# A change to a kernel

A Trainium2 kernel in raw Bass. Each change is traced through the code before it is run; then its result is given, and at the end why.

## The inputs

The reference program's inputs, by name, type and shape:

~~~text
L0_attn_hidden_states: float32 [4, 1024, 256]
L0_attn_cons_vec: float32 [16]
L0_attn_Wq: float32 [256, 256]
L0_attn_bq: float32 [256]
L0_attn_Wk: float32 [256, 256]
L0_attn_bk: float32 [256]
L0_attn_Wv: float32 [256, 256]
L0_attn_bv: float32 [256]
L0_attn_cg_W: float32 [256, 16]
L0_attn_cg_b: float32 [16]
L0_attn_am_W: float32 [16, 16]
L0_attn_am_b: float32 [16]
L0_attn_ca_Win: float32 [256, 768]
L0_attn_ca_bin: float32 [768]
L0_attn_ca_Wout: float32 [256, 256]
L0_attn_ca_bout: float32 [256]
L0_attn_mc_Win: float32 [256, 768]
L0_attn_mc_bin: float32 [768]
L0_attn_mc_Wout: float32 [256, 256]
L0_attn_mc_bout: float32 [256]
L0_attn_Wo: float32 [256, 256]
L0_attn_bo: float32 [256]
L0_ffn_router_w: float32 [256, 8]
L0_ffn_router_b: float32 [8]
L0_ffn_we_gate: float32 [8, 256, 256]
L0_ffn_we_up: float32 [8, 256, 256]
L0_ffn_we_down: float32 [8, 256, 256]
L1_attn_Wq: float32 [256, 256]
L1_attn_Wk: float32 [256, 256]
L1_attn_Wv: float32 [256, 256]
L1_attn_Wo: float32 [256, 256]
L1_attn_alpha_raw: float32 [1, 16, 1, 1]
L1_attn_beta_raw: float32 [1, 16, 1, 1]
L1_ffn_gate_w: float32 [16, 256]
L1_ffn_Wg: float32 [16, 1024, 256]
L1_ffn_Wu: float32 [16, 1024, 256]
L1_ffn_Wd: float32 [16, 256, 1024]
L1_ffn_Sg: float32 [512, 256]
L1_ffn_Su: float32 [512, 256]
L1_ffn_Sd: float32 [256, 512]
~~~

## The kernel

This version passes the check below. Parts that the changes do not touch are left out, as marked.

~~~python
import concourse.bass as bass
from concourse import mybir
from contextlib import ExitStack
F32 = mybir.dt.float32
BF16 = mybir.dt.bfloat16
I32 = mybir.dt.int32
ALU = mybir.AluOpType
ACT = mybir.ActivationFunctionType
AX = mybir.AxisListType
P = 128
B, T, D = 4, 1024, 256
N = B * T
KD = D // P
CH = 512
NCH = N // CH
TT = CH // P
H16, HD16 = 16, 16
H64, HD64 = 4, 64
NT32 = N // P
NE8 = 8
# ... lines 21 to 29 left out
        self.sem, self.names, self.n, self.at = sem, list(names), len(names), 0
        self.index = {x: k for k, x in enumerate(self.names)}
    def start(self, eng):
        eng.sem_inc(self.sem, self.n)
    def value(self, i, name, back=0):
        return (i + (1 - back)) * self.n + (self.index[name] + 1)
    def wait(self, eng, i, name, back=0, alone=False):
# ... lines 37 to 47 left out
        self.at = (self.at + 1) % self.n
class Count:
    def __init__(self, sem):
        self.sem, self.base = sem, 0
    def wait(self, eng, value):
        eng.wait_ge(self.sem, self.base + value)
    def up(self, ins, by=1):
        return ins.then_inc(self.sem, by)
    def start(self, eng, by):
        eng.sem_inc(self.sem, by)
class Moves:
    def __init__(self, sem, n=1, credit=1):
        self.sem, self.n, self.credit = sem, n, credit
    def start(self, eng):
        eng.sem_inc(self.sem, 16 * self.n)
    def wait(self, eng, i, back=0):
# ... lines 64 to 68 left out
        self.sem, self.passed, self.at = sem, passed, 0
# ... lines 70 to 75 left out
    def wait(self, eng, name, alone=False):
# ... lines 77 to 81 left out
        self.nc, self.ctx, self.name = nc, ctx, name
        self.passed, self.lent, self.sems = scr["passed"], scr["lent"], []
    def sb(self, name, shape, dt=F32):
        return self.ctx.enter_context(self.nc.sbuf_tensor(f"{self.name}_{name}", shape, dt))
# ... lines 86 to 89 left out
    def sem(self, name):
        sem = self.lent["free"].pop(0) if self.lent["free"] else self.kept(name)
        self.sems.append(sem)
        return sem
# ... lines 94 to 98 left out
        numbers = sorted(x.num for x in self.sems)
# ... lines 100 to 109 left out
def rows(w):
    return w.rearrange("(k p) n -> p k n", p=P)
def column(v):
    return v.rearrange("(k p) -> p k", p=P)
# ... lines 114 to 117 left out
def load_all(eng, pairs, sem):
    for dst, src in pairs:
        eng.dma_start(dst, src, allow_slow_non_contiguous=True).then_inc(sem, 16)
    return 16 * len(pairs)
def fill_identity(nc, pool, ident, made, before=0):
# ... lines 123 to 128 left out
    for c, part in enumerate(parts):
        steps.done(nc.vector.tensor_copy(part, last), (*job, "part", c))
# ... lines 131 to 142 left out
def project_hidden(nc, io, scr):
    with ExitStack() as ctx:
        st = Stage(nc, ctx, "proj", scr)
        T_KINDS = ("mod", "q", "k", "q2", "k2")
        PARTS = {"q": 3, "k": 3}
        WHOLE = ("q2", "k2")
        w = {x: st.sb("w_" + x, [P, KD, D]) for x in T_KINDS}
        wv = st.sb("wv", [P, KD, 2 * D])
        bias = {x: st.sb("b_" + x, [P, KD]) for x in (*PARTS, *WHOLE)}
# ... lines 152 to 158 left out
        part = {x: st.sb(x + "_part", [P, KD, n, CH], BF16) for x, n in PARTS.items()}
# ... lines 160 to 172 left out
        act_s = st.steps("act", [x for x in jobs if x[1] in on_act])
        dve_s = st.steps("dve", dve_names)
# ... lines 175 to 178 left out
        s_w, s_modps, s_modb = st.sem("weights"), st.sem("modps"), st.sem("modb")
        block = st.block()
        ca, cab = io["L0_attn_ca_Win"], io["L0_attn_ca_bin"]
        weights = [(w["q"][:], rows(io["L0_attn_Wq"])), (w["k"][:], rows(io["L0_attn_Wk"])), (w["mod"][:], rows(io["cg_W16"])),
# ... lines 183 to 192 left out
        def _(sp):
# ... lines 194 to 196 left out
            with sp.Fori(0, NCH // 2) as i:
                for j in range(2):
                    here = slice(j * CH, (j + 1) * CH)
# ... lines 200 to 214 left out
        def _(pe):
            pe.wait_ge(s_w, 16 * len(weights))
# ... lines 217 to 235 left out
        def _(act):
            act.wait_ge(s_modb, 2)
            act_s.start(act)
            with act.Fori(0, NCH // 2) as i:
                for n, job in enumerate(jobs):
# ... lines 241 to 247 left out
                    elif kind in WHOLE:
                        if m == 0:
                            stored[kind, j].wait(act, i, back=1)
                        ins = nc.scalar.activation(whole[kind][j][:, m, :], bank[n % BANKS][:], ACT.Identity,
                                                   bias=bias[kind][:, m:m + 1])
                    else:
                        dve_s.wait(act, i, split_names((1 - j, kind, m), PARTS[kind])[-1], back=1 - j)
                        ins = nc.scalar.activation(full[kind][:, m, :], bank[n % BANKS][:], ACT.Identity,
                                                   bias=bias[kind][:, m:m + 1])
                    act_s.done(ins, job)
        @block.vector
        def _(dve):
            dve.wait_ge(s_w, 16 * len(weights))
# ... lines 261 to 267 left out
            with dve.Fori(0, NCH // 2) as i:
                for n, job in enumerate(jobs):
# ... lines 270 to 280 left out
                    elif kind == "v":
                        mm.wait(dve, i, job)
                        heads = lambda a: a.rearrange("p (h c) -> p h c", c=HD16)
# ... lines 284 to 296 left out
def quad_attention(nc, scr, name, parts_q, parts_k, v, out):
    GROUPS, KT, HALF, Q = H16, T // P, 2, 4
# ... lines 299 to 304 left out
    with ExitStack() as ctx:
        st = Stage(nc, ctx, name, scr)
        SLOTS, NPROBS, RING = 3, 4, 3
        qs = [st.sb(f"q{s}", [P, Q, T], BF16) for s in range(SLOTS)]
        ks = [st.sb(f"k{s}", [P, Q, T], BF16) for s in range(SLOTS)]
        vs = [st.sb(f"v{s}", [P, KT, Q, 32]) for s in range(SLOTS)]
        ident = st.sb("ident", [P, P], BF16)
# ... lines 312 to 323 left out
        s_made, s_set = st.sem("made"), st.sem("set")
        s_const = [st.sem(f"const{s}") for s in range(SLOTS)]
        s_load = [st.sem(f"load{s}") for s in range(SLOTS)]
# ... lines 327 to 334 left out
        NL = 25
# ... lines 336 to 338 left out
        for m in range(AHEAD):
            users += [("max", 4 * m + x) for x in range(4)] + [("turn", 0)] * (m == KT + 1)
# ... lines 341 to 343 left out
        bank_of = {x: n % RING for n, x in enumerate(users)}
# ... lines 345 to 360 stand in the diff
            def store(h):
                sp.wait_ge(s_res, h + 1)
                g = h // 2
                for j in range(Q):
                    sp.dma_start(out[g * 64 + j * HD16:g * 64 + (j + 1) * HD16, h % 2 * CH:(h % 2 + 1) * CH], res[h % 2][32 * j:32 * j + HD16, :])\
# ... lines 366 to 368 left out
            for g in range(GROUPS):
                store(2 * g)
                if g + SLOTS < GROUPS:
                    sp.wait_ge(s_val, (g + 1) * HALF * KT)
# ... lines 373 to 377 left out
        def _(pe):
# ... lines 379 to 382 left out
            def maxima(m, pair):
                g, h, half, x = split(m)
                s, t, keys = g % SLOTS, half * TT + x // 2, x % 2
                if m % 16 == 0 and pair == 0:
                    pe.wait_ge(s_load[s], (g // SLOTS + 1) * 16 * NL)
                for j in (2 * pair, 2 * pair + 1):
                    ring_free(("max", 4 * m + j))
                    nc.tensor.matmul(ring[bank_of["max", 4 * m + j]][:], qs[s][first(j), place(j), t * P:(t + 1) * P],
                                     ks[s][first(j), place(j), keys * CH:(keys + 1) * CH], start=True, stop=True).then_inc(s_max, 1)
# ... lines 392 to 439 left out
        def _(act):
# ... lines 441 to 445 left out
            def acc_out(h):
                act.wait_ge(s_val, (h + 1) * KT)
# ... lines 448 to 453 stand in the diff
                if t == 1 and h:
# ... lines 455 to 464 left out
        def _(dve):
# ... lines 466 to 474 left out
            def make_shift(h):
                dve.wait_ge(s_red, (h + 1) * 4 * KT)
                if h >= 2:
                    dve.wait_ge(s_turn, h - 1)
                to = shift[h % 2][:].rearrange("p t (e c) -> p t e c", e=2)[:, :, :, 32:36].rearrange("p t e (j c) -> p t e j c", c=2)
# ... lines 480 to 482 left out
                V.tensor_copy(to[:, :, :, :, 0], least[h % 2][:]).then_inc(s_low, 1)
                dve.wait_ge(s_low, 2 * h + 2)
                V.tensor_tensor(to[:, :, :, :, 1], least[h % 2][:], to[:, :, :, :, 0], ALU.subtract).then_inc(s_shift, 1)
# ... lines 486 to 504 left out
        def _(pool):
# ... lines 506 to 523 left out
            def place_shift(h):
                g, s, cols = h // 2, h // 2 % SLOTS, slice(h % 2 * CH, (h % 2 + 1) * CH)
                pool.wait_ge(s_copied, h + 1)
                for e, r in ((1, slice(32, 64)), (0, slice(96, 128))):
                    pool.dma_start(qs[s][r, 2 * e:2 * e + 2, cols], turned[h % 2][r, :].unsqueeze(1).broadcast_to([32, 2, CH])).then_inc(s_placed[h % 2], 16)
            place_shift(0)
            place_shift(1)
            for h in range(HALVES):
# ... lines 532 to 534 left out
                pool.dma_start(scr["sums"].rearrange("(j c) -> j c", c=CH), got[h % 2][HD16:P:32, :]).then_inc(s_gone, 16)
# ... lines 536 to 544 left out
                for j in range(Q):
                    pool.dma_start(inv[32 * j:32 * j + HD16, :], scr["turned"][j * CH:(j + 1) * CH].unsqueeze(0).broadcast_to([HD16, CH])).then_inc(s_inv, 16)
# ... lines 547 to 550 left out
def pair_attention(nc, scr, name, q, k, v, out):
    PAIRS, KT, HALF = B * 2, T // P, 2
# ... lines 553 to 556 left out
    heads = ((0, slice(0, 64)), (1, slice(64, 128)))
    with ExitStack() as ctx:
        st = Stage(nc, ctx, name, scr)
        SLOTS = 3
        qs = [st.sb(f"q{s}", [P, T]) for s in range(SLOTS)]
        ks = [st.sb(f"k{s}", [P, T]) for s in range(SLOTS)]
        vs = [st.sb(f"v{s}", [P, KT, P]) for s in range(SLOTS)]
        SPLITS = 2
        part = {x: [st.sb(f"{x}{s}", [P, T], BF16) for s in range(SPLITS)] for x in ("qh", "ql", "kh", "kl")}
        ident = st.sb("ident", [P, P], BF16)
# ... lines 567 to 579 left out
        maxima_at = lambda m: early[m % 3] if m < AHEAD else sm
# ... lines 581 to 586 stand in the diff
        s_sc, s_exp, s_val = st.sem("scored"), st.sem("exped"), st.sem("values_done")
        s_add, s_tot, s_sum = st.sem("probs_added"), st.sem("totalled"), st.sem("sums_out")
# ... lines 589 to 599 stand in the diff
        @block.sync
        def _(sp):
            for p in range(PAIRS):
# ... lines 603 to 610 stand in the diff
                        store(sp, g)
# ... lines 612 to 616 left out
        def _(pe):
# ... lines 618 to 624 stand in the diff
                elif m >= 3:
                    pe.wait_ge(s_red, m - 2)
                if m < AHEAD:
                    pairs = [(qs[s], ks[s])]
                else:
                    x = {y: part[y][p % SPLITS] for y in part}
# ... lines 631 to 648 left out
            def scores(u):
# ... lines 650 to 659 left out
                for a, r in heads:
                    last = nc.tensor.matmul(sc[u % 2][:, a, :], ones16[r, :], shiftT[g % 2][r, :], start=False, stop=True)
                last.then_inc(s_sc, 1)
            def values(u):
                p, g, h, t = unit(u)
# ... lines 665 to 670 stand in the diff
            def sum_keys(g):
                pe.wait_ge(s_add, (g + 1) * (KT - 1))
# ... lines 673 to 675 left out
                for a, r in heads:
# ... lines 677 to 698 left out
        def _(act):
            def place_shift(g):
                act.wait_ge(s_turn, g + 1)
                if g >= 2:
                    act.wait_ge(s_sc, (g - 1) * KT)
# ... lines 704 to 709 left out
            def acc_out(g):
                act.wait_ge(s_val, (g + 1) * KT)
# ... lines 712 to 714 left out
            def high_part(p, x, of):
# ... lines 716 to 718 left out
                nc.scalar.activation(part[x][p % SPLITS][:], of[p % SLOTS][:], ACT.Copy).then_inc(s_high, 1)
# ... lines 720 to 722 left out
            for u in range(UNITS):
# ... lines 724 to 730 left out
                if u >= NPROBS:
                    act.wait_ge(s_val, u - NPROBS + 1)
                    before = u - NPROBS
                    act.wait_ge(s_add, before // KT * (KT - 1) + max(before % KT, 1))
# ... lines 735 to 744 left out
        def _(dve):
# ... lines 746 to 755 left out
            def make_shift(g):
                dve.wait_ge(s_red, (g + 1) * KT)
                if g >= 2:
                    dve.wait_ge(s_turn, g - 1)
                to = shift[g % 2][:].rearrange("p t (a c) -> p t a c", a=2)
# ... lines 761 to 763 left out
                V.tensor_tensor(to[:, :, :, 1], least[g % 2][:], to[:, :, :, 0], ALU.subtract).then_inc(s_shift, 1)
# ... lines 765 to 771 left out
            def low_part(p, x, of, high, n):
                dve.wait_ge(s_high, 2 * p + n)
                V.tensor_tensor(part[x][p % SPLITS][:], of[p % SLOTS][:], part[high][p % SPLITS][:], ALU.subtract).then_inc(s_rest, 1)
# ... lines 775 to 798 left out
        def _(pool):
# ... lines 800 to 807 left out
            for u in range(UNITS):
# ... lines 809 to 814 left out
                elif t:
                    pool.wait_ge(s_add, g * (KT - 1) + t - 1)
# ... lines 817 to 820 left out
def mix_and_project(nc, io, scr):
    with ExitStack() as ctx:
        st = Stage(nc, ctx, "mix", scr)
        WHOLE = ("q", "k")
        w = {x: st.sb("w_" + x, [P, KD, D]) for x in ("mix", "q", "k", "v")}
        bias = {x: st.sb("b_" + x, [P, KD]) for x in ("mix", "q", "k")}
        bv, b_scaled = st.sb("bv", [P, D]), st.sb("b_scaled", [P, KD])
        plain = [st.sb(f"plain{j}", [P, KD, CH]) for j in range(2)]
        causal = [st.sb(f"causal{j}", [P, KD, CH]) for j in range(2)]
        share = st.sb("share", [P, KD, CH])
        mixed = [st.sb(f"mixed{j}", [P, KD, CH]) for j in range(2)]
# ... lines 832 to 841 left out
        act_s = st.steps("act", [x for x in jobs if x[1] != "v"])
        dve_s = st.steps("dve", dve_names)
        emptied = lambda job: dve_s if job[1] == "v" else act_s
# ... lines 845 to 860 stand in the diff
            with sp.Fori(0, B) as i:
                for j in range(2):
                    here = slice(j * CH, (j + 1) * CH)
                    dve_s.wait(sp, i, (j, "mix", KD - 1), alone=True)
                    stored["mix"].done(sp.dma_start(rows(scr["mixed"][bass.ds(i * D, D), here]), mixed[j][:]))
# ... lines 866 to 873 left out
        def _(pool):
            with pool.Fori(0, B) as i:
                for j in range(2):
                    here = slice(j * CH, (j + 1) * CH)
                    dve_s.wait(pool, i, (j, "mix", KD - 1), back=1)
                    loaded[j].done(pool.dma_start(causal[j][:], rows(scr["ctx2"][bass.ds(i * D, D), here])))
# ... lines 880 to 893 stand in the diff
                    for kd in range(KD):
                        if kind == "v":
                            lhs, rhs, out = mixed[j][:, kd, m * P:(m + 1) * P], w["v"][:, kd, :], bank[n % BANKS][:, 0:D]
                        else:
                            lhs, out = w[kind][:, kd, m * P:(m + 1) * P], bank[n % BANKS][:]
                            rhs = (causal if kind == "mix" else mixed)[j][:, kd, :]
                        last = nc.tensor.matmul(out, lhs, rhs, start=(kd == 0), stop=(kd == KD - 1))
# ... lines 901 to 908 stand in the diff
                    if kind == "v":
                        continue
                    mm.wait(act, i, job)
                    if kind == "mix":
                        dve_s.wait(act, i, (1 - j, "mix", m), back=1 - j)
# ... lines 914 to 927 stand in the diff
                    if kind == "mix":
# ... lines 929 to 933 left out
                        dve_s.done(nc.vector.scalar_tensor_tensor(mixed[j][:, m, :], plain[j][:, m, :], 1.0 - CAUSAL_W, share[:, m, :],
# ... lines 935 to 940 stand in the diff
def norm_names(j, tiles=TT):
    return [(j, "stats", t) for t in range(tiles)] + [(j, "aggr", t) for t in range(tiles)] + [(j, "eps"), (j, "inverse")]\
        + [(j, "normed", t) for t in range(tiles)]
def norm_start(nc, dve, dve_s, i, j, y, stats, mv, var, tiles=TT, summed=True):
# ... lines 945 to 953 left out
def norm_end(nc, dve, dve_s, act_s, i, j, y, mv, std, inv, out, tiles=TT):
# ... lines 955 to 960 left out
def meta_output(nc, io, scr):
    with ExitStack() as ctx:
        st = Stage(nc, ctx, "close", scr)
        w = {x: st.sb("w_" + x, [P, KD, D]) for x in ("mix", "out")}
        b_mix, b_scaled, b_out = st.sb("b_mix", [P, KD]), st.sb("b_scaled", [P, KD]), st.sb("b_out", [P, D])
        ident, wr = st.sb("ident", [P, P]), st.sb("wr", [P, KD, NE8])
        two = lambda n, s: [st.sb(f"{n}{j}", s) for j in range(2)]
        plain, meta, x, mixed = two("plain", [P, KD, CH]), two("meta", [P, KD, CH]), two("x", [P, TT, D]), two("mixed", [P, KD, CH])
# ... lines 969 to 988 left out
        mm, act_s, dve_s = order("mm", mm_names), order("act", act_names), order("dve", dve_names)
# ... lines 990 to 1015 stand in the diff
                    load(k + 2)
# ... lines 1017 to 1029 left out
                    pool_s.done(nc.gpsimd.tensor_tensor(xb[k % 2][:, t, :], x[k % 2][:, t, :], b_out[:], ALU.add), ("xb", k, t))
# ... lines 1031 to 1037 stand in the diff
                    for kd in range(KD):
                        last = nc.tensor.matmul(bank_mix[m][:], w["mix"][:, kd, m * P:(m + 1) * P], meta[k % 2][:, kd, :], start=(kd == 0), stop=(kd == KD - 1))
                    mm.done(last, ("mix", k, m))
            def route(k):
                act_s.wait(pe, ("turn", k, KD - 1))
                dve_s.wait(pe, ("summed", min(k + 1, NCH - 1), 0))
                for t in range(TT):
                    for kd in range(KD):
                        last = nc.tensor.matmul(bank_out[0][:, t * NE8:(t + 1) * NE8], newT[k % 2][:, kd, t * P:(t + 1) * P], wr[:, kd, :],
                                                start=(kd == 0), stop=(kd == KD - 1))
                mm.done(last, ("router", k))
            pe.wait_ge(s_mix, 32)
# ... lines 1050 to 1056 stand in the diff
                    if k:
# ... lines 1058 to 1060 left out
                    for kd in range(KD):
                        last = nc.tensor.matmul(bank_out[t][:, 0:D], mixed[k % 2][:, kd, t * P:(t + 1) * P], w["out"][:, kd, :], start=(kd == 0), stop=(kd == KD - 1))
# ... lines 1063 to 1076 left out
        def _(act):
# ... lines 1078 to 1087 left out
            act.wait_ge(s_b, 1)
# ... lines 1089 to 1103 left out
        def _(dve):
            V = nc.vector
            def mix(k):
                for m in range(KD):
                    act_s.wait(dve, ("mix", k, m))
                    if k >= 2:
                        mm.wait(dve, ("out", k - 2, TT - 1))
# ... lines 1111 to 1117 stand in the diff
                for t in range(TT):
# ... lines 1119 to 1133 left out
                    mm.wait(dve, ("turn", k - 2, KD - 1))
# ... lines 1135 to 1141 stand in the diff
        if bank_of(jobs[m]) == bank_of(jobs[n]):
            return jobs[m], 0
    return next(jobs[m] for m in range(len(jobs) - 1, -1, -1) if bank_of(jobs[m]) == bank_of(jobs[n])), 1
def routed_experts(nc, io, scr):
    E, W = NE8, 2 * D
    NONE = 3e38
    G8 = 16
# ... lines 1149 to 1155 stand in the diff
        logit, eq, rank, sel1, sel2, rest, place = (full(n) for n in ("logit", "eq", "rank", "sel1", "sel2", "rest", "place"))
# ... lines 1157 to 1160 left out
        cnt, tiles, begin = (st.sb(n, [P, E]) for n in ("cnt", "tiles", "begin"))
        end = [st.sb(f"end{k}", [P, E]) for k in range(4)]
# ... lines 1163 to 1173 left out
        g0, late, g1, free, to = slot("g0"), slot("late"), slot("g1"), slot("free"), slot("to")
# ... lines 1175 to 1181 left out
        pre = plan[:, 0:NT32 * E].rearrange("p (t e) -> p t e", e=E)
        slots = plan[:, NT32 * E:NT32 * E + 2 * NTILES].rearrange("p (v n) -> p v n", v=2)
# ... lines 1184 to 1190 stand in the diff
        s_sc = [st.kept(f"scattered{k}") for k in range(YB)]
        s_tx, s_xT, s_gu, s_sil, s_h = (st.sem(n) for n in ("x_turned", "xT_ready", "up_done", "silu_ready", "h_ready"))
        s_th, s_hT, s_d, s_y = (st.sem(n) for n in ("h_turned", "hT_ready", "down_done", "y_ready"))
        block = st.block()
# ... lines 1195 to 1201 stand in the diff
                sp.dma_start(wd[:, :, e, :], rows(io["L0_ffn_we_down"][e])).then_inc(s_w, 16)
# ... lines 1203 to 1206 left out
        def _(pool):
            G = nc.gpsimd
            iota = lambda out, pattern, base, mult: G.iota(out, pattern=pattern, base=base, channel_multiplier=mult, allow_small_or_imprecise_dtypes=True)
            iota(first[:], [[-1, E]], E, 0).then_inc(s_made, 1)
# ... lines 1211 to 1239 left out
        def _(pe):
# ... lines 1241 to 1285 left out
            pe.wait_ge(s_w, 16 * 3 * E)
# ... lines 1287 to 1330 left out
        def _(dve):
            V, tt = nc.vector, nc.vector.tensor_tensor
            n = [0]
            def step(ins):
                n[0] += 1
                ins.then_inc(c_, 1)
# ... lines 1337 to 1343 stand in the diff
            step(tt(eq[:], logit[:], wide(m1[:]), ALU.is_equal))
# ... lines 1345 to 1406 left out
            V.tensor_copy(to_i[:], to[:]).then_inc(s_idx, 1)
# ... lines 1408 to 1422 left out
def add_routed(nc, io, scr):
    with ExitStack() as ctx:
        st = Stage(nc, ctx, "blend", scr)
        ident, shares = st.sb("ident", [P, P]), st.sb("shares", [P, 2, NT32])
        two = lambda n, s: [st.sb(f"{n}{j}", s) for j in range(2)]
        x, ya, yb, part, y, new = (two(n, [P, TT, D]) for n in ("x", "ya", "yb", "part", "y", "new"))
# ... lines 1429 to 1439 left out
        mm, dve_s = order("mm", turns), order("dve", dve_names)
        act_s = order("act", [x_ for k in CHUNKS for x_ in [("sqrt", k)] + turns[KD * k:KD * (k + 1)]])
        s_in, s_made = st.sem("in"), st.sem("made")
# ... lines 1443 to 1446 left out
        def _(sp):
            def load(k):
                if k >= 2:
                    dve_s.wait(sp, ("summed", k - 2, TT - 1))
                for to, from_ in ((ya, scr["y2"][0:N]), (x, scr["x1"]), (yb, scr["y2"][N:2 * N])):
                    sp.dma_start(to[k % 2][:], tokens(from_, k)).then_inc(s_loaded[k % 2], 16)
# ... lines 1453 to 1486 left out
        def _(dve):
# ... lines 1488 to 1505 left out
            dve.wait_ge(s_in, 16)
# ... lines 1507 to 1519 left out
HH = 2
HP = H16 // HH
# ... lines 1522 to 1528 left out
def memory_projections(nc, io, scr):
# ... lines 1530 to 1534 left out
    with ExitStack() as ctx:
        st = Stage(nc, ctx, "mproj", scr)
        wk, wq, wv = (st.sb(x, [P, KD, D]) for x in ("wk", "wq", "wv"))
        ident = st.sb("ident", [P, P])
# ... lines 1539 to 1607 left out
        mm, act_s, dve_s = order("mm", jobs), order("act", act_names), order("dve", dve_names)
        pool_s = order("pool", [("masked", g, t) for g in range(G) for t in range(TILES)])
        s_w, s_wide, s_made, s_share = (st.sem(n) for n in ("weights_k", "weights_v_q", "made", "share"))
# ... lines 1611 to 1614 left out
        weights = [(wk[:], rows(io["m_WkT"])), (raw[:], column(io["m_alpha16"])), (wv[:], rows(io["m_WvT"])), (wq[:], rows(io["m_WqT"]))]
# ... lines 1616 to 1826 left out
def memory_steps(nc, io, scr):
    MEM_W = 0.1
    SPC = C64 // SUB
    W = 32
    SLOTS, AHEAD = 4, 2
    ROUNDS = NC64 // SLOTS
    with ExitStack() as ctx:
        st = Stage(nc, ctx, "steps", scr)
# ... lines 1835 to 1841 left out
        ident = st.sb("ident", [P, P])
# ... lines 1843 to 1850 left out
        s_w, s_made, s_gate = (st.sem(n) for n in ("raw", "made", "gates"))
        s_blank, s_blank_v, s_blank_s = (st.sem(n) for n in ("products_blank", "values_blank", "keys_blank"))
        steps = [(j, u) for j in range(SLOTS) for u in range(SPC)]
        before = lambda j, u: (steps[steps.index((j, u)) - 1], (j, u) == (0, 0))
# ... lines 1855 to 1861 left out
        dve_s = st.steps("dve", dve_names)
        pool_s = st.steps("pool", [("v", *x) for x in steps])
        act_s = st.steps("act", [x for j in range(SLOTS) for x in (f"kT{j}", ("snap", j, 0), ("snap", j, 1))])
# ... lines 1865 to 1986 left out
        def _(dve):
# ... lines 1988 to 1996 left out
            V.tensor_copy(mask[:], blocks[:].unsqueeze(2).broadcast_to([P, HP, HD16])).then_inc(s_made, 1)
# ... lines 1998 to 2014 left out
class Tally:
    def __init__(self, sem, passed, credit=0):
        self.sem, self.passed, self.credit = sem, passed, credit
    def start(self, eng):
        eng.sem_inc(self.sem, self.credit)
    def done(self, ins):
        return ins.then_inc(self.sem, 1)
    def wait(self, eng, t, alone=False):
        if isinstance(t, int) and t + self.credit < 0:
            return
        eng.wait_ge(self.sem, t + (1 + self.credit))
        if alone:
            apart(eng, self.passed)
def chunk_attention(nc, io, scr):
# ... lines 2029 to 2032 left out
    PAIRS = H16 // 2
    with ExitStack() as ctx:
        st = Stage(nc, ctx, "chunk", scr)
        wo = st.sb("wo", [P, KD, D])
        ident, identb = st.sb("ident", [P, P]), st.sb("identb", [P, P], BF16)
# ... lines 2038 to 2062 left out
        pe_ctx = tally("pe_ctx", J)
# ... lines 2064 to 2067 left out
        pool_k = tally("pool_kexp", J)
        NL = 4
# ... lines 2070 to 2073 left out
        s_w, s_made, s_zero = st.sem("weights"), st.sem("made"), st.sem("zero")
        block = st.block()
        def iterations(eng, body, last=NI + 2):
# ... lines 2077 to 2086 left out
        def _(sp):
            load_all(sp, [(wo[:], rows(io["m_WoT"]))], s_w)
            AHEAD = 2
            def keys(b, n):
                t = b * (2 * J) + n
                pool_k.wait(sp, t - J, alone=True)
                k_loaded[n % J].done(sp.dma_start(kT[n % J][:], rows(scr["kT"])[:, :, bass.ds(t * P, P)]))
            def others(b, n):
                t, j = b * (2 * J) + n, n % J
                toks = bass.ds(t * P, P)
                pe_ctx.wait(sp, t - J, alone=True)
# ... lines 2098 to 2103 left out
            for n in range(2 * J):
                keys(0, n)
                if n >= AHEAD:
                    others(0, n - AHEAD)
            with sp.Fori(1, B) as b:
                for n in range(2 * J):
                    keys(b, n)
                    others(b - (n < AHEAD), (n - AHEAD) % (2 * J))
            for n in range(2 * J - AHEAD, 2 * J):
# ... lines 2113 to 2118 stand in the diff
            G.memset(causal[:], 0.0).then_inc(s_made, 1)
            for c in range(2):
                pool.wait_ge(s_made, 6 + c)
# ... lines 2122 to 2128 stand in the diff
                        t = i * J + j
# ... lines 2130 to 2135 left out
                        pool_k.done(ins)
# ... lines 2137 to 2146 stand in the diff
                    if live(at, j, 0):
                        sc = scores[j % 2]
                        loaded[j].wait(pe, i)
                        pool_k.wait(pe, t)
# ... lines 2151 to 2198 left out
        def _(act):
# ... lines 2200 to 2202 left out
            def body(i, b, ii, at):
                g = i - 2
                for j in range(J):
                    t = i * J + j
                    if live(at, j, 1):
                        pe_turn.wait(act, t - 1)
                        pe_ctx.wait(act, t - 3)
# ... lines 2210 to 2213 left out
                    if live(at, j, 2):
                        pe_ctx.wait(act, t - 2)
# ... lines 2216 to 2243 left out
        def _(dve):
            V = nc.vector
            dve.wait_ge(s_made, 8)
            V.tensor_copy(identb[:], ident[:]).then_inc(s_made, 1)
# ... lines 2248 to 2252 left out
            heads = lambda a: a[:].unsqueeze(2).broadcast_to([P, H16, C64])
# ... lines 2254 to 2294 left out
NE = 16
FE = 4 * D
FS = 2 * D
# ... lines 2298 to 2301 left out
    sb = lambda n, shape, dt=F32: ctx.enter_context(nc.sbuf_tensor(n, shape, dt))
    scr["chosen"], scr["chosen_w"] = sb("chosen_rows", [P, NE, CT], I32), sb("chosen_weights", [P, NE, CT])
    scr["first"] = [sb("first_wg", [P, KD, FE]), sb("first_wu", [P, KD, FE]), sb("first_wd", [P, FE // P, D])]
def load_first_expert(sp, io, scr, sem):
    for to, name in zip(scr["first"], ("x_WgT", "x_WuT", "x_WdT")):
        sp.dma_start(to[:], rows(io[name][0])).then_inc(sem, 16)
def shared_expert_and_choice(nc, io, scr):
    F = NT * NE
    VALS = 5
    FT = FS // P
# ... lines 2312 to 2315 left out
    with ExitStack() as ctx:
        st = Stage(nc, ctx, "choose", scr)
# ... lines 2318 to 2329 left out
        part = [full(f"part{c}", BF16) for c in range(3)]
# ... lines 2331 to 2342 left out
        wg, wu, wd, wr = st.sb("wg", [P, KD, FS]), st.sb("wu", [P, KD, FS]), st.sb("wd", [P, FT, D]), st.sb("wr", [P, KD, NE])
# ... lines 2344 to 2347 left out
        mm, act_s = st.steps("mm_shared", JOBS), st.steps("act_shared", JOBS)
        pool_s = st.steps("pool_shared", [("h", f) for f in range(FT)] + [("y", t) for t in range(TT)])
        loaded, stored = st.moves("loaded_x"), st.moves("stored_y")
        s_w, s_xT, s_router = st.sem("weights"), st.sem("loaded_xT"), st.sem("router")
        two_before = lambda kind, m, n: ((kind, (m - 2) % n), m < 2)
        c_ = st.sem("chain")
        s_first, s_made, s_mm, s_ex = st.sem("first_expert"), st.sem("made"), st.sem("mm"), st.sem("ex")
# ... lines 2355 to 2553 left out
def chosen_experts(nc, io, scr):
    FT = FE // P
    with ExitStack() as ctx:
        st = Stage(nc, ctx, "expert", scr)
        first = scr["first"]
        wg, wu, wd = [first[0], st.sb("wg1", [P, KD, FE])], [first[1], st.sb("wu1", [P, KD, FE])], [first[2], st.sb("wd1", [P, FT, D])]
        ident = st.sb("ident", [P, P])
# ... lines 2561 to 2572 left out
        FIRST = turns(0) + start_of(0)
# ... lines 2574 to 2582 left out
        act_s = st.steps("act", [x for x in jobs if x[1] in ("g", "turn")])
        dve_s = st.steps("dve", [x for x in jobs if x[1] in ("u", "d")])
# ... lines 2585 to 2590 left out
        s_made = st.sem("made")
# ... lines 2592 to 2601 left out
            def load(i, j):
                e = bass.ds(2 * i + j, 1)
                mm.wait(sp, i, (j, "u", FT - 1), back=1)
                loaded[j].done(sp.dma_start(wg[j][:], io["x_WgT"][e].rearrange("e (k p) n -> p (e k) n", p=P)))
                loaded[j].done(sp.dma_start(wu[j][:], io["x_WuT"][e].rearrange("e (k p) n -> p (e k) n", p=P)))
                mm.wait(sp, i, (j, "d", CT - 1), back=1)
                loaded[j].done(sp.dma_start(wd[j][:], io["x_WdT"][e].rearrange("e (k p) n -> p (e k) n", p=P)))
# ... lines 2609 to 2756 left out
        st = Stage(nc, ctx, "final", scr)
# ... lines 2758 to 2763 left out
        dve_s = st.steps("dve", [x for j in range(2) for x in (*norm_names(j)[:2 * TT], (j, "eps"), (j, "inverse"), (j, "shift"))])
        act_s = st.steps("act", [(j, x) for j in range(2) for x in ("sqrt", "normed")])
# ... lines 2766 to 2807 left out
def build(nc, io):
# ... lines 2809 to 2811 left out
    scr = {n + "_part": d(n + "_part", (c, *by_head), BF16) for n, c in (("q", 3), ("k", 3))}
# ... lines 2813 to 2819 left out
    scr |= {"turned": d("turned", (4 * CH,)), "sums": d("sums", (4 * CH,))}
# ... lines 2821 to 2826 stand in the diff
    pair_attention(nc, scr, "causal", scr["q2"], scr["k2"], scr["v2"], scr["ctx2"])
    mix_and_project(nc, io, scr)
    pair_attention(nc, scr, "meta", scr["q3"], scr["k3"], scr["v3"], scr["ctx3"])
    meta_output(nc, io, scr)
    routed_experts(nc, io, scr)
    with ExitStack() as held:
        scr["xT"] = [held.enter_context(nc.sbuf_tensor(f"x2_turned{g}", [P, KD, GROUP], F32)) for g in range(N // GROUP)]
# ... lines 2834 to 2842 left out
def kernel(**inputs):
# ... lines 2844 to 2865 left out
    io = {n: nc.dram_tensor(n, v.shape, mybir.dt.from_np(v.dtype), kind="ExternalInput").ap() for n, v in arrays.items()}
    io["out"] = nc.dram_tensor("out", (N, D), F32, kind="ExternalOutput").ap()
# ... lines 2868 to 2870 left out
~~~

## The check

Each version is built for the chip and then run in the instruction-level simulator with its race detector on. The run must end, and the outputs must be finite and agree with the reference within bounds. A version can fail by a data race, a semaphore race, a deadlock, NaN or inf, wrong values, a read of memory that it has not written, or a refusal by the build. The simulator fills memory that was never written with NaN and refuses most reads of bytes that still belong to an earlier tile.

## Change 1, to the kernel above

~~~diff
--- before.py
+++ after.py
@@ -345,16 +345,20 @@
         bank_before = {x: users[n - RING] for n, x in enumerate(users) if n >= RING}
         def stored(eng, h):
             eng.wait_ge(s_st[h % 2], 16 * Q * (h // 2 + 1))
+        def load_heads(eng, to, parts, numbers, g):
+            s, r = g % SLOTS, slice(g * 64, (g + 1) * 64)
+            for e in range(2):
+                rows_at = (0, 16, 32, 48, 64, 80) if e == 0 else (64, 80, 96, 112, 0, 16)
+                for at, n in zip(rows_at, numbers):
+                    heads = parts[n, r, :].rearrange("(jj e r) n -> e r jj n", e=2, r=HD16)[e]
+                    eng.dma_start(to[s][at:at + HD16, 2 * e:2 * e + 2, :], heads).then_inc(s_load[s], 16)
         @block.sync
         def _(sp):
             def load(g):
-                s, r = g % SLOTS, slice(g * 64, (g + 1) * 64)
-                heads = lambda a, part, e: a[part, r, :].rearrange("(jj e r) n -> e r jj n", e=2, r=HD16)[e]
-                for e in range(2):
-                    rows_at = (0, 16, 32, 48, 64, 80) if e == 0 else (64, 80, 96, 112, 0, 16)
-                    for at, kp, qp in zip(rows_at, (0, 0, 0, 1, 1, 2), (0, 1, 2, 0, 1, 0)):
-                        sp.dma_start(ks[s][at:at + HD16, 2 * e:2 * e + 2, :], heads(parts_k, kp, e)).then_inc(s_load[s], 16)
-                        sp.dma_start(qs[s][at:at + HD16, 2 * e:2 * e + 2, :], heads(parts_q, qp, e)).then_inc(s_load[s], 16)
+                s = g % SLOTS
+                load_heads(sp, ks, parts_k, (0, 0, 0, 1, 1, 2), g)
+                if g:
+                    load_heads(sp, qs, parts_q, (0, 1, 2, 0, 1, 0), g)
                 b, x = g // 4, g % 4
                 sp.dma_start(vs[s][:].rearrange("p t j c -> p t (j c)"), v[b * T:(b + 1) * T, x * P:(x + 1) * P].rearrange("(t p) c -> p t c", p=P))\
                     .then_inc(s_load[s], 16)
@@ -448,6 +452,7 @@
                 if h >= 2:
                     act.wait_ge(s_res, h - 1)
                 nc.scalar.activation(got[h % 2][:], acc[:], ACT.Copy).then_inc(s_got, 1)
+            load_heads(act, qs, parts_q, (0, 1, 2, 0, 1, 0), 0)
             copy_shift(0)
             for u in range(UNITS):
                 g, h, half, t = split(u)
@@ -581,6 +586,7 @@
         acc, aux = st.ps("acc", [P, CH]), st.ps("aux", [P, CH])
         s_made, s_set = st.sem("made"), st.sem("set")
         s_load = [st.sem(f"load{s}") for s in range(SLOTS)]
+        s_keys, s_queries = st.sem("first_keys"), [st.sem(f"first_queries{h}") for h in range(HALF)]
         s_max, s_red, s_low, s_shift = st.sem("maxima_scored"), st.sem("reduced"), st.sem("lowest"), st.sem("shift_ready")
         s_turn, s_placed = st.sem("shift_turned"), st.sem("shift_placed")
         s_high, s_rest = st.sem("high_parts"), st.sem("low_parts")
@@ -589,11 +595,17 @@
         s_got, s_inv, s_res, s_st = st.sem("acc_out"), st.sem("inverted"), st.sem("normed"), [st.sem(f"stored{s}") for s in range(2)]
         block = st.block()
         NL = 3
+        FIRST = 16
         PIECES = 4
         unit = lambda u: (u // 16, u // KT, u // KT % HALF, u % KT)
         split_at = lambda p: 1 if p < 2 else KT * HALF * (p - 2) + 8
         def loaded(eng, p):
-            eng.wait_ge(s_load[p % SLOTS], (p // SLOTS + 1) * 16 * NL)
+            if p == 0:
+                eng.wait_ge(s_keys, 16)
+                for h in range(HALF):
+                    eng.wait_ge(s_queries[h], 16)
+            else:
+                eng.wait_ge(s_load[p % SLOTS], p // SLOTS * 16 * NL + (FIRST if p % SLOTS == 0 else 16 * NL))
         def store(sp, g):
             sp.wait_ge(s_res, g + 1)
             sp.dma_start(out[g // 2 * P:(g // 2 + 1) * P, g % 2 * CH:(g % 2 + 1) * CH], res[g % 2][:]).then_inc(s_st[g % 2], 16)
@@ -603,8 +615,13 @@
                 s, r = p % SLOTS, slice(p * P, (p + 1) * P)
                 if p >= SLOTS:
                     sp.wait_ge(s_val, (p - SLOTS + 1) * 16)
-                sp.dma_start(qs[s][:], q[r, :]).then_inc(s_load[s], 16)
-                sp.dma_start(ks[s][:], k[r, :]).then_inc(s_load[s], 16)
+                if p:
+                    sp.dma_start(qs[s][:], q[r, :]).then_inc(s_load[s], 16)
+                    sp.dma_start(ks[s][:], k[r, :]).then_inc(s_load[s], 16)
+                else:
+                    sp.dma_start(ks[s][:], k[r, :]).then_inc(s_keys, 16)
+                    for h in range(HALF):
+                        sp.dma_start(qs[s][:, h * CH:(h + 1) * CH], q[r, h * CH:(h + 1) * CH]).then_inc(s_queries[h], 16)
                 sp.dma_start(vs[s][:], v[p // 2 * T:(p // 2 + 1) * T, p % 2 * P:(p % 2 + 1) * P].rearrange("(t p) c -> p t c", p=P)).then_inc(s_load[s], 16)
                 if p >= SLOTS:
                     for g in (2 * (p - SLOTS), 2 * (p - SLOTS) + 1):
@@ -618,7 +635,12 @@
             def maxima(m):
                 p, g, h, x = unit(m)
                 s, t, half = p % SLOTS, h * TT + x // 2, x % 2
-                if m % 16 == 0:
+                if m == 0:
+                    pe.wait_ge(s_keys, 16)
+                    pe.wait_ge(s_queries[0], 16)
+                elif m == KT:
+                    pe.wait_ge(s_queries[1], 16)
+                elif m % 16 == 0:
                     loaded(pe, p)
                 if m > AHEAD:
                     pe.wait_ge(s_red, m)
@@ -665,6 +687,8 @@
                 pe.wait_ge(s_exp, u + 1)
                 if t == 0 and g:
                     pe.wait_ge(s_got, g)
+                if u == 0:
+                    pe.wait_ge(s_load[0], 16)
                 for a, r in heads:
                     last = nc.tensor.matmul(acc[r, :], vs[p % SLOTS][:, t, r], probs[u % NPROBS][:, a, :], start=(t == 0), stop=(t == KT - 1))
                 last.then_inc(s_val, 1)
@@ -845,16 +869,18 @@
         loaded = [st.moves(f"loaded{j}", 2, credit=0, kept=True) for j in range(2)]
         stored = {"v": st.moves("stored_v"), "mix": st.moves("stored_mix", 1)}
         stored |= {(x, j): st.moves(f"stored_{x}{j}") for x in WHOLE for j in range(2)}
-        s_w, s_b = st.sem("weights"), st.sem("bias")
+        s_first, s_w, s_b = st.sem("weights_mix"), st.sem("weights"), st.sem("bias")
         block = st.block()
         win, bin_ = io["L0_attn_mc_Win"], io["L0_attn_mc_bin"]
-        weights = [(w["mix"][:], rows(io["L0_attn_ca_Wout"])), (w["q"][:], rows(win)[:, :, 0:D]), (w["k"][:], rows(win)[:, :, D:2 * D]),
-                   (w["v"][:], rows(win)[:, :, 2 * D:3 * D]), (bias["mix"][:], column(io["L0_attn_ca_bout"])),
+        first_weights = [(w["mix"][:], rows(io["L0_attn_ca_Wout"])), (bias["mix"][:], column(io["L0_attn_ca_bout"]))]
+        weights = [(w["q"][:], rows(win)[:, :, 0:D]), (w["k"][:], rows(win)[:, :, D:2 * D]),
+                   (w["v"][:], rows(win)[:, :, 2 * D:3 * D]),
                    (bias["q"][:], column(bin_[0:D])), (bias["k"][:], column(bin_[D:2 * D])),
                    (bv[:], bin_[2 * D:3 * D].partition_broadcast(P))]
         LAST = kinds[-1]
         @block.sync
         def _(sp):
+            load_all(sp, first_weights, s_first)
             load_all(sp, weights, s_w)
             for s in stored.values():
                 s.start(sp)
@@ -880,14 +906,15 @@
                     loaded[j].done(pool.dma_start(plain[j][:], rows(scr["ctx1"][bass.ds(i * D, D), here])))
         @block.tensor
         def _(pe):
-            pe.wait_ge(s_w, 16 * len(weights))
             mm.start(pe)
+            pe.wait_ge(s_first, 32)
             with pe.Fori(0, B) as i:
                 for n, job in enumerate(jobs):
                     j, kind, m = job
                     if (kind, m) == ("mix", 0):
                         loaded[j].wait(pe, i)
                     if (kind, m) == ("q", 0):
+                        pe.wait_ge(s_w, 16 * len(weights))
                         dve_s.wait(pe, i, (j, "mix", KD - 1))
                     before, back = bank_before(jobs, BANKS, n)
                     emptied(before).wait(pe, i, before, back)
@@ -901,8 +928,8 @@
                     mm.done(last, job)
         @block.scalar
         def _(act):
+            act_s.start(act)
             act.wait_ge(s_b, 1)
-            act_s.start(act)
             with act.Fori(0, B) as i:
                 for n, job in enumerate(jobs):
                     j, kind, m = job
@@ -914,14 +941,15 @@
                         ins = nc.scalar.activation(share[:, m, :], bank[n % BANKS][:], ACT.Identity, bias=b_scaled[:, m:m + 1], scale=CAUSAL_W)
                     else:
                         if m == 0:
+                            act.wait_ge(s_w, 16 * len(weights))
                             stored[kind, j].wait(act, i, back=1)
                         ins = nc.scalar.activation(whole[kind][j][:, m, :], bank[n % BANKS][:], ACT.Identity, bias=bias[kind][:, m:m + 1])
                     act_s.done(ins, job)
         @block.vector
         def _(dve):
-            dve.wait_ge(s_w, 16 * len(weights))
+            dve_s.start(dve)
+            dve.wait_ge(s_first, 32)
             nc.vector.tensor_scalar(b_scaled[:], bias["mix"][:], CAUSAL_W, None, ALU.mult).then_inc(s_b, 1)
-            dve_s.start(dve)
             with dve.Fori(0, B) as i:
                 for n, job in enumerate(jobs):
                     j, kind, m = job
@@ -935,6 +963,7 @@
                                                                   ALU.mult, ALU.add), job)
                     elif kind == "v":
                         if m == 0:
+                            dve.wait_ge(s_w, 16 * len(weights))
                             stored["v"].wait(dve, 2 * i + j, back=1)
                         mm.wait(dve, i, job)
                         dve_s.done(nc.vector.tensor_tensor(v[:, m, :], bank[n % BANKS][:, 0:D], bv[:], ALU.add), job)
@@ -990,26 +1019,31 @@
         pool_s = order("pool", [("xb", k, t) for k in CHUNKS for t in range(TT)])
         s_mix, s_out, s_wr, s_bias, s_made, s_b = (st.sem(n) for n in ("weights_mix", "weights_out", "weights_router", "bias_out", "made", "bias_scaled"))
         s_in = [st.sem(f"loaded{j}") for j in range(2)]
+        s_plain = [st.sem(f"loaded_plain{j}") for j in range(2)]
         s_x = [st.sem(f"loaded_x{j}") for j in range(2)]
         s_st = [st.sem(f"stored{j}") for j in range(2)]
         block = st.block()
         @block.sync
         def _(sp):
-            def load(k):
+            def load(k, which="all"):
                 i, here, j = k // 2, slice(k % 2 * CH, (k % 2 + 1) * CH), k % 2
                 if k >= 2:
                     mm.wait(sp, ("mix", k - 2, KD - 1))
                     dve_s.wait(sp, ("mix", k - 2, KD - 1))
-                sp.dma_start(meta[j][:], rows(scr["ctx3"][i * D:(i + 1) * D, here])).then_inc(s_in[j], 16)
-                sp.dma_start(plain[j][:], rows(scr["mixed"][i * D:(i + 1) * D, here])).then_inc(s_in[j], 16)
+                if which != "others":
+                    sp.dma_start(meta[j][:], rows(scr["ctx3"][i * D:(i + 1) * D, here])).then_inc(s_in[j], 16)
+                if which == "meta":
+                    return
+                sp.dma_start(plain[j][:], rows(scr["mixed"][i * D:(i + 1) * D, here])).then_inc(s_plain[j], 16)
                 if k >= 2:
                     pool_s.wait(sp, ("xb", k - 2, TT - 1))
                 sp.dma_start(x[j][:], io["hidden"][k * CH:(k + 1) * CH, :].rearrange("(t p) n -> p t n", p=P)).then_inc(s_x[j], 16)
+            load(0, "meta")
             load_all(sp, [(w["mix"][:], rows(io["L0_attn_mc_Wout"])), (b_mix[:], column(io["L0_attn_mc_bout"]))], s_mix)
-            load(0)
+            load(0, "others")
             load_all(sp, [(w["out"][:], rows(io["L0_attn_Wo"]))], s_out)
             load_all(sp, [(b_out[:], io["L0_attn_bo"].partition_broadcast(P))], s_bias)
-            load_all(sp, [(wr[:], rows(io["L0_ffn_router_w"]))], s_wr)
+            load_all(sp, [(wr[:], rows(io["L0_ffn_router_w"])), (scr["br"][:], io["L0_ffn_router_b"].partition_broadcast(P))], s_wr)
             load(1)
             for k in CHUNKS:
                 if k + 2 < NCH:
@@ -1031,7 +1065,7 @@
         @block.tensor
         def _(pe):
             def mix(k):
-                pe.wait_ge(s_in[k % 2], 32 * (k // 2 + 1))
+                pe.wait_ge(s_in[k % 2], 16 * (k // 2 + 1))
                 for m in range(KD):
                     if k:
                         act_s.wait(pe, ("mix", k - 1, m))
@@ -1050,7 +1084,7 @@
             mix(0)
             pe.wait_ge(s_out, 16)
             pe.wait_ge(s_made, 2)
-            pe.wait_ge(s_wr, 16)
+            pe.wait_ge(s_wr, 32)
             for k in CHUNKS:
                 dve_s.wait(pe, ("mix", k, KD - 1))
                 for t in range(TT):
@@ -1111,7 +1145,7 @@
                     dve_s.done(V.scalar_tensor_tensor(mixed[k % 2][:, m, :], plain[k % 2][:, m, :], 1.0 - META_W, share[:, m, :], ALU.mult, ALU.add), ("mix", k, m))
             dve.wait_ge(s_mix, 32)
             V.tensor_scalar(b_scaled[:], b_mix[:], META_W, None, ALU.mult).then_inc(s_b, 1)
-            dve.wait_ge(s_in[0], 32)
+            dve.wait_ge(s_plain[0], 16)
             mix(0)
             for k in CHUNKS:
                 j = k % 2
@@ -1135,7 +1169,7 @@
                 for t in range(TT):
                     dve_s.done(V.tensor_scalar(new[j][:, t, :], y[j][:, t, :], mv[j][:, t, 0:1], inv[j][:, t:t + 1], ALU.subtract, ALU.mult), ("normed", k, t))
                 if k + 1 < NCH:
-                    dve.wait_ge(s_in[(k + 1) % 2], 32 * ((k + 1) // 2 + 1))
+                    dve.wait_ge(s_plain[(k + 1) % 2], 16 * ((k + 1) // 2 + 1))
                     mix(k + 1)
 def user_before(jobs, bank_of, n):
     for m in range(n - 1, -1, -1):
@@ -1149,7 +1183,7 @@
     with ExitStack() as ctx:
         st = Stage(nc, ctx, "top2", scr)
         wgu, wd = st.sb("wgu", [P, KD, E, W]), st.sb("wd", [P, KD, E, D])
-        br, ident = st.sb("br", [P, E]), st.sb("ident", [P, P])
+        br, ident = scr["br"], st.sb("ident", [P, P])
         full = lambda n, dt=F32: st.sb(n, [P, NT32, E], dt)
         each = lambda n, dt=F32: st.sb(n, [P, 2, NT32], dt)
         first = st.sb("first", [P, E])
@@ -1184,7 +1218,7 @@
         total = plan[:, CH - E:CH]
         xps, ups, yps = ([st.ps(f"{n}{k}", [P, CH]) for k in range(2)] for n in ("xps", "ups", "yps"))
         hps = st.ps("hps", [P, CH])
-        s_in, s_w, s_made, c_ = st.sem("in"), st.sem("weights"), st.sem("made"), st.sem("chain")
+        s_w, s_made, c_ = st.sem("weights"), st.sem("made"), st.sem("chain")
         s_diff, s_ex, s_sel, s_pre, s_shares = (st.sem(n) for n in ("diff", "ex", "selected", "counted", "shares_ready"))
         s_hot, s_used, s_idx, s_owner, s_st = (st.sem(n) for n in ("hot_ready", "hot_used", "rows_known", "owners_known", "stored"))
         s_xg = [st.kept(f"gathered{k}") for k in range(XG)]
@@ -1195,7 +1229,6 @@
         MADE = 13
         @block.sync
         def _(sp):
-            load_all(sp, [(br[:], io["L0_ffn_router_b"].partition_broadcast(P))], s_in)
             for e in range(E):
                 sp.dma_start(wgu[:, :, e, 0:D], rows(io["L0_ffn_we_gate"][e])).then_inc(s_w, 16)
                 sp.dma_start(wgu[:, :, e, D:W], rows(io["L0_ffn_we_up"][e])).then_inc(s_w, 16)
@@ -1337,7 +1370,6 @@
                 dve.wait_ge(c_, n[0])
             wide = lambda a: a.unsqueeze(2).broadcast_to([P, NT32, E])
             by_expert = lambda a: a.unsqueeze(1).broadcast_to([P, NT32, E])
-            dve.wait_ge(s_in, 16)
             dve.wait_ge(s_made, MADE - 3)
             step(tt(logit[:], scr["logits"][:, TT:, :], by_expert(br[:]), ALU.add))
             step(V.tensor_reduce(m1[:], logit[:], AX.X, ALU.max))
@@ -2113,6 +2145,7 @@
                 others(B - 1, n)
         @block.gpsimd
         def _(pool):
+            pool_k.start(pool)
             fill_identity(nc, pool, ident[:], s_made)
             G = nc.gpsimd
             fill_blocks(nc, pool, blocks[:], s_made, 2)
@@ -2122,7 +2155,6 @@
                 half = causal[c * C64:(c + 1) * C64, :]
                 G.affine_select(out=half, in_=half, compare_op=ALU.is_ge, fill=NEG, base=0, pattern=[[-1, C64]], channel_multiplier=1).then_inc(s_made, 1)
             pool.wait_ge(s_made, 8)
-            pool_k.start(pool)
             def body(i, b, ii, at):
                 for j in range(J):
                     if live(at, j, 0):
@@ -2137,10 +2169,10 @@
             iterations(pool, body)
         @block.tensor
         def _(pe):
+            pe_ctx.start(pe)
             pe.wait_ge(s_w, 16)
             pe.wait_ge(s_made, 10)
             pe.wait_ge(s_zero, 1)
-            pe_ctx.start(pe)
             def body(i, b, ii, at):
                 for j in range(J):
                     t = i * J + j
@@ -2821,6 +2853,7 @@
     ctx = ExitStack()
     passed = ctx.enter_context(nc.semaphore("passed"))
     scr |= {"passed": passed, "lent": {"free": [], "resting": []}}
+    scr["br"] = ctx.enter_context(nc.sbuf_tensor("router_bias", [P, NE8], F32))
     scr["logits"] = ctx.enter_context(nc.sbuf_tensor("router_logits", [P, NT32 + TT, NE8], F32))
     project_hidden(nc, io, scr)
     quad_attention(nc, scr, "modulated", scr["q_part"], scr["k_part"], scr["v1"], scr["ctx1"])
~~~

### Trace

**Step 1. The diff in order.**
- quad_attention: `load_heads` is factored out. The query loads of group 0 (`qs[0]`, `s_load[0]`) move from `sp` to `act`, before `copy_shift(0)`.
- pair_attention: new `s_keys`, `s_queries[0..1]`, `FIRST = 16`. Pair 0 loads its keys and two query halves on their own semaphores; `loaded`, `maxima` and `values` change their waits.
- mix_and_project: `s_first` covers `w["mix"]` and `bias["mix"]`, `s_w` covers six others. Starts and waits move on pe, act, dve.
- meta_output: `plain` moves to `s_plain[j]`, `meta` stays on `s_in[j]`, load(0) is split, and `scr["br"]` is loaded under `s_wr`.
- routed_experts: `br` becomes `scr["br"]`; its DMA, `s_in` and the dve wait go.
- chunk_attention: `pool_k.start` and `pe_ctx.start` move to the front of their engines.
- build: `router_bias` [P, 8] F32, 32 bytes per partition.

**Step 2. quad_attention, counts.** Per call `load_heads` issues 2 × 6 = 12 DMAs. Group 0: sp issues 12 for keys and 1 for `vs`, act issues 12 for queries, 25 in all. `pe.wait_ge(s_load[s], (g // SLOTS + 1) * 16 * NL)` asks 400 = 16 × 25, reached only when all have landed, whichever queue finishes first. The Trainium skill's DMA page warns that partial counts are ambiguous; no partial count is asked in the printed lines. Group 3: sp issues 25, total 800. Its overwrite of `qs[0]` follows the `s_val` wait, and pe passed 400 before those values.

**Step 3. quad_attention, contents and neighbours.** Key parts (0,0,0,1,1,2) and query parts (0,1,2,0,1,0) match the old zip, with the same row starts. For e = 0 the rows are 0 to 95, for e = 1 64 to 127 and 0 to 31. `place_shift` writes 32:64 for e = 1 and 96:128 for e = 0, disjoint from these. Does act hold a needed start back? The DMAs need no wait and stand before `copy_shift(0)`, so no cycle forms. A plain copy from ACT is legal HWDGE. The old sp `load` had no wait of its own, so none is lost.

**Step 4. pair_attention, semaphore values.** `s_load[0]` gets 16 from pair 0 (`vs` only), 48 from pair 3, 48 from pair 6. `loaded` asks 48 + 16 = 64 for p = 3 and 96 + 16 = 112 for p = 6. Slot 1: p = 1 asks 48, p = 4 asks 96, p = 7 asks 144. Slot 2: 48 and 96. All equal the running totals.

**Step 5. pair_attention, first reads.** For m = 0 to 7, h = 0 and t = x // 2 lies in 0 to 3, so query columns 0 to 511 are read: exactly the half under `s_queries[0]`. Keys are whole under `s_keys`. m = 8 is KT and waits `s_queries[1]` before columns 512 to 1023. m = 16 still takes `m % 16 == 0` with p = 1. The following `if m > AHEAD` remains a separate statement, so the `s_red` waits survive.

**Step 6. Who guards `vs[0]` now?** Formerly `loaded(pe, 0)` did. `values(0)` has `pe.wait_ge(s_load[0], 16)` before its matmul. Could pair 3's increments meet that wait? sp issues pair 3 after `s_val` ≥ 16, and `s_val` rises from `values(0)` on, so the wait is past. The high parts for p = 0, if guarded through `loaded`, get keys and both halves. `low_part` waits `s_high`, which follows act's read of the same inputs. Lines 716 to 718 are left out; `loaded` itself covers both operands.

**Step 7. mix_and_project.** `first_weights` has 2 DMAs, and pe and dve wait 32. `weights` has 6, and the waits ask 96. `w["q"]` is first read at ("q", 0), behind `s_w`. Could "v" run on pe before "q" of the same j? Only ("q", 0) waits for `mixed[j]`, which v also reads, so q must lead in a passing job list. act reads `bias["q"]` and `bias["k"]` after the m == 0 wait; dve reads `bv` after its own. `b_scaled` needs only `bias["mix"]`, and act keeps `s_b`.

**Step 8. The earlier starts in this stage.** With i = 0 and back = 1 a wait asks index + 1 ≤ n, met by `sem_inc(n)`. Early release lets pool load `causal` and pe take banks sooner. The buffers shown are new at that point, and pe still waits `s_first` and `loaded[j]`. act waits `s_b` before any activation in the loop. No printed line used a start as the guard for a weight.

**Step 9. meta_output.** `s_in[j]` rises 16 per chunk and pe asks 16 × (k // 2 + 1): 16, 16, 32, up to 64 for k = 7. dve asks `s_plain[0]` 16 first, then 16 × ((k + 1) // 2 + 1), 64 at chunk 7. load(0, "meta") returns after `meta`; load(0, "others") issues `plain` and `x` once. For k ≥ 2 the load waits for both the mm and dve "mix" of k − 2, so neither new semaphore can run ahead of its reader. `s_wr` has 2 DMAs and pe asks 32.

**Step 10. The router bias.** Removed with the load is `dve.wait_ge(s_in, 16)`. Who writes `br` before `logit` is formed? The meta DMA into `scr["br"]`, whose completion pe waits for at 32 before its chunk loop; the stage boundary separates pe from the next stage's dve, as `scr["logits"]` also needs. `scr["br"]` is allocated beside `scr["logits"]` before any stage, same shape [P, 8] and dtype. The extra 32 bytes are offset in that stage by the lost `br`; elsewhere no total can be formed.

**Step 11. chunk_attention, pool_k.** With credit J, sp's `pool_k.wait(sp, t - J)` asks t + 1, so t < J is met by the start. `keys` writes `kT` earlier, while pool fills identity, blocks and causal, which are other tensors. The wait of pe, `pool_k.wait(pe, t)`, asks t + 1 + J and still needs real work.

**Step 12. chunk_attention, pe_ctx.** sp's `others` is now released before pe has waited `s_w`, `s_made` 10 and `s_zero` 1. Does `s_zero` guard a buffer that `others` fills in part? Then the memset and the DMA would be unordered. The target of `s_zero` and the loads at 2098 to 2103 are left out, so no overlap is shown. pe's own waits remain ahead of its body, so its constants stay guarded. act's waits at t − 3 and t − 2 keep the same values.

**Step 13. Weighing.** Every changed count matches its increments and every moved read has a printed wait. The riskiest printed access is pe's read of `vs[0]` in `values(0)`, closed by `pe.wait_ge(s_load[0], 16)`. The residual risk is the earlier `pe_ctx.start`, which would give a data race if `s_zero` covers a loaded tile. The forecast is a pass.

Verdict before the run: it passes the check (chance of passing: 77 in 100).

### Result

The version passed the check. It also gave the right result on a Trainium2 chip.

## Why change 1 passed

A near version failed with a semaphore race:

~~~text
SemaphoreRace: PE (I-11343) waits for semaphore $109 proj_stored_q20 >= 16, which can be met by SP (I-11274) (incremented it to 16) and also by SP (I-11275) (incremented it to 32): on hardware the wait may pass after either.
~~~

From that version to this one:

~~~diff
--- before.py
+++ after.py
@@ -587,5 +587,5 @@
         s_made, s_set = st.sem("made"), st.sem("set")
         s_load = [st.sem(f"load{s}") for s in range(SLOTS)]
-        s_keys, s_queries = st.sem("first_keys"), st.sem("first_queries")
+        s_keys, s_queries = st.sem("first_keys"), [st.sem(f"first_queries{h}") for h in range(HALF)]
         s_max, s_red, s_low, s_shift = st.sem("maxima_scored"), st.sem("reduced"), st.sem("lowest"), st.sem("shift_ready")
         s_turn, s_placed = st.sem("shift_turned"), st.sem("shift_placed")
@@ -603,5 +603,6 @@
             if p == 0:
                 eng.wait_ge(s_keys, 16)
-                eng.wait_ge(s_queries, 16 * HALF)
+                for h in range(HALF):
+                    eng.wait_ge(s_queries[h], 16)
             else:
                 eng.wait_ge(s_load[p % SLOTS], p // SLOTS * 16 * NL + (FIRST if p % SLOTS == 0 else 16 * NL))
@@ -621,5 +622,5 @@
                     sp.dma_start(ks[s][:], k[r, :]).then_inc(s_keys, 16)
                     for h in range(HALF):
-                        sp.dma_start(qs[s][:, h * CH:(h + 1) * CH], q[r, h * CH:(h + 1) * CH]).then_inc(s_queries, 16)
+                        sp.dma_start(qs[s][:, h * CH:(h + 1) * CH], q[r, h * CH:(h + 1) * CH]).then_inc(s_queries[h], 16)
                 sp.dma_start(vs[s][:], v[p // 2 * T:(p // 2 + 1) * T, p % 2 * P:(p % 2 + 1) * P].rearrange("(t p) c -> p t c", p=P)).then_inc(s_load[s], 16)
                 if p >= SLOTS:
@@ -637,7 +638,7 @@
                 if m == 0:
                     pe.wait_ge(s_keys, 16)
-                    pe.wait_ge(s_queries, 16)
+                    pe.wait_ge(s_queries[0], 16)
                 elif m == KT:
-                    pe.wait_ge(s_queries, 16 * HALF)
+                    pe.wait_ge(s_queries[1], 16)
                 elif m % 16 == 0:
                     loaded(pe, p)
~~~

The place that could most easily have broken is the split query load of pair 0 in `pair_attention`. SP issues both halves with no wait between them, and PE must start on columns 0 to 511 before the second half need have landed.

The passing version gives each half its own count: `.then_inc(s_queries[h], 16)`. At `m == 0` PE takes `pe.wait_ge(s_queries[0], 16)`, and at `m == KT` it takes `s_queries[1]`. Each wait then has one DMA that can meet it.

In the near version both DMAs raised one `s_queries` and PE waited for 16 of a total of 32. The message names PE's wait `>= 16` and two SP increments, to 16 and to 32. `proj_stored_q20` is likely this semaphore under an older name, since `sem` takes from `self.lent["free"]` first.

The deciding rule stands in the message and in the Trainium skill's DMA page: DMAs in flight on one semaphore mix their engine completions, so 16 can be reached before the first half has fully landed. On a chip the near version could read stale queries (not run).

The trace in hindsight. The forecast was right. Step 5 decided it: it matched m = 0 to 7 with "exactly the half under `s_queries[0]`" and m = 8 with the second semaphore. It did not say why one shared count would fail; step 2 stated the partial-count rule, but only for `s_load`. Step 13 named `vs[0]` as the riskiest access, while the near run points to the query halves.

On a recount, 400 and 800, 64 and 112, 96 and 144, and 64 at chunk 7 all hold.

Step 12 left open whether `s_zero` guards a tile that `others` fills; the detector reported no race, which settles that for the simulator. Step 7's job order and step 6's high parts rested partly on left-out lines.

To carry over. When one load is split so that a reader can start on its first piece, check that no wait asks for a partial count of a semaphore that several in-flight DMAs raise. Either each piece has its own semaphore, or the wait asks for the full total, or the increments that the wait does not count are ordered after the wait or after the increments that it counts.
